# A change to a kernel

A Trainium2 kernel in raw Bass. Each change is traced through the code before it is run; then its result is given, and at the end why.

## The inputs

From the reference program:

~~~python
kernel_name = 'mk_early_fusion_d1_tok_img256_r4_0eaefa'
~~~

The reference program's inputs, by name, type and shape:

~~~text
x: float32 [16, 3, 224, 224]
txt: float32 [16, 32, 64]
L0_tok_W_embed: float32 [192, 64]
L0_tok_b_embed: float32 [64]
L0_tok_W_gcn: float32 [3, 64, 64]
L0_tok_b_gcn: float32 [3, 64]
L0_tok_W_out: float32 [64, 64]
L0_tok_b_out: float32 [64]
L0_tok_edge_index: int32 [2, 3024]
L0_attn_Wqkv: float32 [64, 192]
L0_attn_Wout: float32 [64, 64]
L0_attn_bout: float32 [64]
L0_attn_gamma: float32 [64]
L0_attn_beta: float32 [64]
L0_ffn_gate_w: float32 [64, 16]
L0_ffn_gate_b: float32 [16]
L0_ffn_w1: float32 [16, 64, 128]
L0_ffn_b1: float32 [16, 128]
L0_ffn_w2: float32 [16, 128, 64]
L0_ffn_b2: float32 [16, 64]
L0_ffn_gamma: float32 [64]
L0_ffn_beta: float32 [64]
~~~

## The kernel

This version passes the check below. Parts that the changes do not touch are left out, as marked.

~~~python
from contextlib import ExitStack
import math
import numpy as np
import concourse.bass as bass
from concourse import mybir
from concourse.alu_op_type import AluOpType as ALU
ACT = mybir.ActivationFunctionType
AX = mybir.AxisListType
F32 = mybir.dt.float32
F16 = mybir.dt.float16
BF16 = mybir.dt.bfloat16
I32 = mybir.dt.int32
GRID, PATCH, CH = 28, 8, 3
NODES = GRID * GRID
D = 64
TXT = 32
SEQ = NODES + TXT
IMAGES = 16
PAIRS = IMAGES // 2
HEADS, DH = 8, 8
TB = 112
NB = NODES // TB
TOK = SEQ // HEADS
NC = SEQ // TOK
LASTIMG = NODES - (NC - 1) * TOK
HALF = NODES // 2
RUN = PATCH // 2
KE = 2 * 2 * CH * PATCH
LAYERS = 3
EXPERTS, FF = 16, 128
GROUP = 4 * TOK
TMPS = 3
STEPS = 4 * EXPERTS
UNITS = STEPS // 2
PER = UNITS // 4
RING = 4
QUARTERS = UNITS // 2
TURNS = tuple(t for u in range(UNITS)
              for t in ((("unit", u), ("fold", (u // PER - 1) % 4)) if u % PER == 1 else (("unit", u),)))
REACH = GRID
EPS = 1e-5
SCALE = float(D) ** -0.5
TINY = 2.0 ** -60
HUGE = 3.0e38
def window(t):
    return max(0, TB * t - REACH), min(NODES, TB * (t + 1) + REACH)
GRAPH = (
# ... lines 48 to 53 left out
PIXELS = tuple(("pixels", "act", k, 40 + 3 * k) for k in range(2 * RUN))
ATTENTION = (
# ... lines 56 to 83 left out
WEIGHTS = (
# ... lines 85 to 89 left out
def build(nc, x, txt, W_embed, b_embed, W_gcn, b_gcn, W_out, b_out, edges, Wqkv, Wout, bout, ga, ba,
          gate_w, gate_b, w1, b1, w2, b2, gf, bf, c_ident, c_iota, c_mask, c_pos, gates_d, out):
    E = edges.shape[1]
    EP = 126
    EC = E // EP
    assert EP * EC == E
    with ExitStack() as ctx:
        def sb(name, shape, dt=F32):
            return ctx.enter_context(nc.sbuf_tensor(name, shape, dt))
        def sem(name):
            return ctx.enter_context(nc.semaphore(name))
        F = ctx.enter_context(nc.psum_tensor("front", [128, 4, 512], F32))
        T = ctx.enter_context(nc.psum_tensor("expert_ps", [128, 4, 512], F32))
        Z, O = T[:, 0:2], T[:, 2:4]
# ... lines 104 to 113 left out
        wk = sb("wk", [128, 128])
        wq = sb("wq", [128, 128])
        wv = sb("wv", [128, 128])
        wvT = sb("wvT", [128, 128])
        watt = sb("watt", [128, 128])
        wmean = sb("wmean", [128, 3])
        bg_rows = sb("bg_rows", [LAYERS, 2, D])
        bg = sb("bg", [128, LAYERS])
        btok = sb("btok", [TOK, D])
        batt = sb("batt", [TOK, D])
        ga_b = sb("ga_b", [TOK, D])
        ba_b = sb("ba_b", [TOK, D])
        gf_b = sb("gf_b", [TOK, D])
        bf_b = sb("bf_b", [TOK, D])
        gateb = sb("gateb", [TOK, EXPERTS])
        rev = sb("rev", [TOK, EXPERTS])
        mhalf = sb("mhalf", [128, 2 * NC])
        gw = sb("gw", [128, EXPERTS])
        gwr = sb("gwr", [128, 2, EXPERTS])
        gw3 = sb("gw3", [128, 3, EXPERTS], BF16)
        w1max = sb("w1max", [FF, EXPERTS])
        w1pow = sb("w1pow", [FF, EXPERTS])
        w1inv = sb("w1inv", [FF, EXPERTS])
        b1n = sb("b1n", [EXPERTS, FF])
        b1s = sb("b1s", [FF, EXPERTS])
        w2s = sb("w2s", [FF, EXPERTS, D])
        b2n = sb("b2n", [PER, 2 * D])
        b2p = sb("b2p", [128, PER])
        fold2 = sb("fold2", [128, D])
        adj = sb("adj", [TB, NB, NODES])
        eidx = sb("eidx", [EP, 2, EC], I32)
        ef = sb("ef", [EP, 2, EC])
        shared = [[sb("shared_0", [128, EC * NODES]), 0], [sb("shared_1", [128, 10216]), 0]]
        alone = []
        def carve(area, shape, dt=F32):
            n = int(np.prod(shape[1:])) * (4 if dt == F32 else 2) // 4
            v = area[0][0:shape[0], area[1]:area[1] + n]
            area[1] += n
            if dt != F32:
                v = v.bitcast(dt)
            names = "abcde"[:len(shape) - 1]
            return v.rearrange(f"p ({' '.join(names)}) -> p {' '.join(names)}", **dict(zip(names, shape[1:])))
        def over(shape, dt=F32):
            n = int(np.prod(shape[1:])) * (4 if dt == F32 else 2) // 4
            for area in shared:
                if area[1] + n <= area[0].shape[1]:
                    return carve(area, shape, dt)
            alone.append(sb(f"alone_{len(alone)}", shape, dt))
            return alone[-1]
# ... lines 163 to 173 left out
        ones16 = sb("ones16", [EP, TB], BF16)
        ones = sb("ones", [TB, TB])
        reach = sb("reach", [EP, EC + 1])
        far_max = sb("far_max", [1, 1])
# ... lines 178 to 183 left out
        X = over([TB, NB, 2 * D])
        H = over([128, NODES])
# ... lines 186 to 195 left out
        ET = over([128, NC, TOK])
# ... lines 197 to 204 left out
        lg = over([TOK, 2 * NC, EXPERTS])
        lg2 = over([TOK, 2 * NC, EXPERTS])
        hit = over([TOK, 2, 2 * NC, EXPERTS])
        ohot = over([TOK, 2, 2 * NC, EXPERTS])
        tv = sb("tv", [TOK, 10, 2 * NC])
# ... lines 210 to 212 left out
        x2T = over([128, 2, 2, SEQ], F16)
        gate = over([TOK, 4, 2, PER, 4])
        hid = over([FF, 4, GROUP])
        gb = over([2 * D, RING, 2, GROUP])
# ... lines 217 to 245 left out
        s_cen = sem("output_weights_centred")
        s_degs = sem("degree_sums")
        s_deg = sem("degrees")
        s_diag = sem("degree_diagonals")
        s_dsrc = sem("source_roots")
        s_ddiag = sem("roots_on_diagonals")
        s_dinv_ps = sem("roots_spread")
        s_dinv = sem("target_roots")
        s_reach = sem("edge_reach")
        s_reachT = sem("edge_reach_turned")
        s_far = sem("far_edges_known")
        s_cnt = sem("edge_counts")
        s_adj = sem("adjacency")
        s_half = sem("exponent_set")
        s_b2 = sem("expert_biases_turned")
        s_fold2 = sem("fold_matrix_set")
        counts = {
            "x_in": 192, "pixels": 2 * RUN, "txt_in": 32, "embedded": 2, "mixed": 4, "nodes": 6,
            "aggregated": 6, "graph": 6, "tokens_ps": 2, "tokens": 3, "stat": 7, "centred": 2, "squared": 3,
            "variance": 3, "rstd": 3, "normed": 3, "x1_turned": 2, "x1T_ready": 2, "keys_ps": 1, "kmax": 1,
            "kexp": 1, "keys_turned": 2, "keys_ready": 2, "kx_ps": 1, "kx_ready": 1, "kq_ps": 1, "kq_ready": 2,
            "vkq_ps": 1, "vkq_ready": 1, "heads_ps": 2, "heads_a": 1, "heads_b": 1, "heads_turned": 2,
            "zT_ready": 2, "attn_ps": 2, "attn": 2, "gam": 1, "hbeta": 1, "hres": 1, "x2_parts": 2, "x2_turned": 2, "x2T_ready": 2,
            "logits_ps": 2, "top2": 16, "top2b": 1, "top2_exp": 1, "gates": 5, "gates_turned": 1, "gates_ready": 1, "gates_out": 16,
            "hidden_ps": STEPS, "hidden": STEPS, "spread_0": 128, "spread_1": 128, "spread_2": 128, "spread_3": 128,
            "outputs_ps": UNITS, "gated": UNITS, "added": UNITS - 4,
            "fold_ps": 4, "summed": 4, "f_stat": 2, "f_squared": 2, "f_variance": 2, "f_rstd": 2,
            "f_normed": 2, "f_gamma": 2, "f_beta": 1, "final": 2, "stored": 32,
        }
        sems = {k: sem("s_" + k) for k in counts}
        def after(eng, name, p, k):
            v = p * counts[name] + k
            if isinstance(v, int) and v <= 0:
                return
            eng.wait_ge(sems[name], v)
        def bc(ap, n):
            return ap.unsqueeze(2).to_broadcast([ap.shape[0], ap.shape[1], n])
        def rows(ap, g):
            return ap.unsqueeze(1).to_broadcast([ap.shape[0], g, ap.shape[1]])
        def flat(ap):
            return ap.rearrange("p c b d -> p (c b) d")
        def bank16(i):
            return F[:, i, :].bitcast(F16)
        block = ctx.enter_context(nc.Block())
        @block.sync
        def _(sp):
            def row_bc(dst, src, n):
                return sp.dma_start(dst[0:TOK, :], src.partition_broadcast(TOK))
# ... lines 294 to 296 left out
            def load_image_part(p, part):
                sh, b, c = part // 6, part // 3 % 2, part % 3
                src = x[bass.ds(2 * p + b, 1)].rearrange("o c (i h) w -> (o c) h i w", h=PATCH)
                r = PATCH * (CH * (2 * sh + b) + c)
                sp.dma_start(xt[r:r + PATCH, :, 0:GRID * PATCH - RUN * sh], src[c, :, :, RUN * sh:]
                             ).then_inc(sems["x_in"], 16)
# ... lines 303 to 331 left out
            def load_text(p):
                after(sp, "hbeta", p, 0)
                after(sp, "centred", p, 1 - 2)
                for b in range(2):
                    sp.dma_start(hL[LASTIMG:TOK, NC - 1, b, :], txt[bass.ds(2 * p + b, 1)].rearrange("o t d -> (o t) d")
                                 ).then_inc(sems["txt_in"], 16)
            def store(p, b):
                after(sp, "final", p, b + 1)
                sp.dma_start(out[bass.ds(2 * p + b, 1)].rearrange("o (c t) d -> (o t) c d", t=TOK), fin[:, b]
                             ).then_inc(sems["stored"], 16)
            def spread(p, par, k):
                if k < RING:
                    after(sp, "gated", p - 1, UNITS - 2 * RING + 2 * k + 2)
                else:
                    after(sp, "gated", p, 2 * (k - RING) + 2)
                g, u = k // 4, 2 * (k % 4)
                for e in range(2):
                    r = 64 * (g % 2) + 32 * e + 4 * u
                    src = gates_d[par, g // 2, r:r + 8].rearrange("r t -> (r t)")
                    sp.dma_start(gb[D * e:D * (e + 1), k % RING].rearrange("p u t -> p (u t)"),
                                 src.partition_broadcast(D)).then_inc(sems[f"spread_{k % RING}"], 16)
            def body(ahead, front, par, ffn, fpar, tail, last=False):
# ... lines 354 to 367 left out
                if front is not None:
                    after(sp, "gates_ready", front, 1)
                    sp.dma_start(gates_d[par].rearrange("b r t -> r b t"), gT[:]).then_inc(sems["gates_out"], 16)
                    after(sp, "gates_out", front, 16)
                    for k in range(RING):
# ... lines 373 to 381 left out
            def put(steps, step, n, p, par):
                for what, where, idx, slot in steps:
                    if where == name and slot == n:
                        step(what, idx, p, par)
# ... lines 386 to 407 left out
        NW = 2 * 7 + 8
        @block.tensor
        def _(pe):
            mm, tr = pe.matmul, pe.transpose
            def embed(p, idx):
                after(pe, "pixels", p, RUN * (idx + 1))
                if idx == 0:
                    after(pe, "tokens", p, 0)
                for t in range(4 * idx, min(4 * idx + 4, NB)):
                    for w in range(RUN):
                        m = mm(F[0:TB, idx, 128 * (t % 4):128 * (t % 4 + 1)], px[:, w, TB * t:TB * (t + 1)],
                               wemb[:, w, :], start=(w == 0), stop=(w == RUN - 1))
                m.then_inc(sems["embedded"], 1)
# ... lines 421 to 453 left out
            def count(q, t, n0, n1, inc):
                if q >= 4:
                    pe.wait_ge(s_adj, inc * (q - 3))
                bank = (Z if q % 4 < 2 else O)[0:TB, q % 2, :]
                s0, s1 = max(n0, TB * t), min(n1, TB * (t + 1))
                for j in range(EC):
                    m = mm(bank[:, 0:n1 - n0], hot[:, 0, j, TB * t:TB * (t + 1)], hot[:, 1, j, n0:n1],
                           start=(j == 0), stop=(j == EC - 1), skip_group_check=True)
                    if j == 0 and s0 < s1:
                        mm(bank[:, s0 - n0:s1 - n0], identb[:], identb[:, s0 - TB * t:s1 - TB * t],
                           start=False, stop=False, skip_group_check=True)
                m.then_inc(s_cnt, inc)
# ... lines 466 to 476 left out
            tr(F[:, 3, 320:336], b1n[:], ident[0:EXPERTS, 0:EXPERTS])
            tr(F[:, 3, 336:336 + PER], b2n[:], ident[0:PER, 0:PER]).then_inc(s_turn, 1)
            def setup_step(what, idx, p, par):
                if what == "w1_turn":
                    pe.wait_ge(s_adj, 2 * NB)
                    for e in range(EXPERTS):
                        t = tr(Z[:, e // 8, D * (e % 8):D * (e % 8 + 1)], w1n[:, e, :], ident[0:D, 0:D])
                    t.then_inc(s_w1t, 1)
                elif what == "w1_back":
                    pe.wait_ge(s_w1c, 6)
                    for e in range(EXPERTS):
                        dst = (O if idx == 0 else Z)[:, e // 8, :].bitcast(F16)
                        t = tr(dst[:, FF * (e % 8):FF * (e % 8 + 1)], w1T[:, idx, e].rearrange("f u k -> f (u k)"),
                               ident16[:])
                    t.then_inc(s_w1p, 1)
            def front_step(what, idx, p, par):
# ... lines 493 to 544 left out
                elif what == "kx":
                    after(pe, "keys_ready", p, 2)
                    for c in range(NC):
                        m = mm(F[:, 2, 0:128], x1[:, c].rearrange("p b d -> p (b d)"), Ek[:, c, :],
                               start=(c == 0), stop=(c == NC - 1))
                    m.then_inc(sems["kx_ps"], 1)
                elif what == "kq":
                    after(pe, "kx_ready", p, 1)
                    mm(F[:, 3, 0:128], kx[:], wq[:], start=True, stop=True).then_inc(sems["kq_ps"], 1)
                elif what == "vkq":
                    after(pe, "kq_ready", p, 2)
                    mm(F[:, 2, 0:128], wvT[:], kq[:], start=True, stop=True).then_inc(sems["vkq_ps"], 1)
                elif what == "heads":
                    after(pe, "vkq_ready", p, 1)
                    for t in range(NC):
                        m = mm(F[0:TOK, 2 + t // 4, 128 * (t % 4):128 * (t % 4 + 1)], x1T[:, t, :], vkq[:],
                               start=True, stop=True)
                        if t % 4 == 3:
                            m.then_inc(sems["heads_ps"], 1)
# ... lines 564 to 571 left out
                elif what == "attn_out":
# ... lines 573 to 575 left out
                    for hp in range(HEADS):
                        m = mm(F[0:TOK, 2 + hp // 4, 128 * (hp % 4):128 * (hp % 4 + 1)], zT[:, hp, :], watt[:],
                               start=True, stop=True)
                        if hp % 4 == 3:
                            m.then_inc(sems["attn_ps"], 1)
                elif what == "x2_turn":
                    after(pe, "x2_parts", p, 2)
                    for b in range(2):
                        for c in range(NC):
                            t = tr(bank16(2 + b)[:, TOK * c:TOK * (c + 1)], x2s[:, c, b].rearrange("p u d -> p (u d)"),
                                   ident16[0:TOK, 0:TOK])
                        t.then_inc(sems["x2_turned"], 1)
                elif what == "logits":
                    after(pe, "x2T_ready", p, 2)
                    if isinstance(p, int) and p == 0:
                        pe.wait_ge(s_gw, 5)
                    for b in range(2):
                        for c in range(NC):
                            m = mm(F[0:TOK, 2 + b, 48 * c:48 * (c + 1)], x2T[:, par, b, TOK * c:TOK * (c + 1)],
                                   gw3[:].rearrange("p u e -> p (u e)"), start=True, stop=True)
                        m.then_inc(sems["logits_ps"], 1)
                elif what == "gates_turn":
                    after(pe, "gates", p, 5)
                    for b in range(2):
                        t = tr(F[:, 2, TOK * b:TOK * (b + 1)],
                               gate[:, 2 * b:2 * b + 2].rearrange("p h e u c -> p (h e u c)"), ident[0:TOK, 0:TOK])
                    t.then_inc(sems["gates_turned"], 1)
            def hidden(p, par, n):
                g, e = divmod(n, EXPERTS)
                if n == 0:
                    after(pe, "x2T_ready", p, 2)
                    if isinstance(p, int) and p == 0:
                        pe.wait_ge(s_w1s, 2)
                after(pe, "hidden", p, n - 1)
                for part in range(2):
                    m = mm(Z[:, n % 2, 0:GROUP], w1s[:, part, e, :],
                           x2T[:, par, g // 2, GROUP * (g % 2):GROUP * (g % 2 + 1)],
                           start=(part == 0), stop=(part == 1))
                m.then_inc(sems["hidden_ps"], 1)
            def bank_free(p, turn):
                kind, k = TURNS[(turn - 2) % len(TURNS)]
                q = p if turn >= 2 else p - 1
                if kind == "unit":
                    after(pe, "gated", q, k + 1)
                else:
                    after(pe, "summed", q - 1 if k == 3 else q, k + 1)
            def ffn_step(p, par, n):
                if n == 0:
                    hidden(p, par, 0)
                    hidden(p, par, 1)
                if n + 2 < STEPS:
                    hidden(p, par, n + 2)
                if n % 2 == 0:
                    return
                u = n // 2
                g, ep = divmod(u, PER)
                turn = TURNS.index(("unit", u))
                bank_free(p, turn)
                after(pe, "hidden", p, n + 1)
                for c in range(4):
                    for e in range(2):
                        m = mm(O[D * e:D * (e + 1), turn % 2, TOK * c:TOK * (c + 1)], w2s[:, 2 * ep + e, :],
                               hid[:, (n - 1 + e) % 4, TOK * c:TOK * (c + 1)], start=True, stop=True)
                m.then_inc(sems["outputs_ps"], 1)
            def final_step(what, g, p, par):
                if what == "fold":
                    turn = TURNS.index(("fold", g))
                    if isinstance(p, int) and p == 0 and g == 0:
                        pe.wait_ge(s_fold2, 2)
                    after(pe, "added", p, 7 * (g + 1))
                    if not (isinstance(p, int) and p == PAIRS - 1 and g == 3):
                        bank_free(p if g < 3 else p + 1, turn)
                    for c in range(4):
                        m = mm(O[0:TOK, turn % 2, D * c:D * (c + 1)], acc[:, g % 2, TOK * c:TOK * (c + 1)], fold2[:],
                               start=True, stop=True)
                    m.then_inc(sems["fold_ps"], 1)
            run(pe, "pe", front_step, ffn_step, final_step, setup_step)
        @block.scalar
        def _(act):
# ... lines 655 to 664 left out
            def pixels(p, k):
                idx, w = divmod(k, RUN)
                if k == 0:
                    after(act, "x_in", p, 192)
                if w == 0:
                    after(act, "embedded", p, idx - 1)
                n = slice(4 * TB * idx, min(4 * TB * (idx + 1), NODES))
                act.copy(px[:, w, n], xt[:].rearrange("p i (j w) -> p w (i j)", w=PATCH)[:, w, n]
                         ).then_inc(sems["pixels"], 1)
# ... lines 674 to 679 left out
            def setup_step(what, idx, p, par):
                if what == "w1_out":
                    act.wait_ge(s_w1p, idx + 1)
                    act.copy(w1s[:, idx].rearrange("p (h e) f -> p h (e f)", h=2), (Z if idx else O)[:].bitcast(F16)
                             ).then_inc(s_w1s, 1)
            def front_step(what, idx, p, par):
# ... lines 686 to 709 left out
                             F[0:TOK, 3, :].rearrange("p (t h e) -> p t h e", t=4, e=DH)).then_inc(sems["heads_b"], 1)
                elif what == "heads_turned":
                    for h in range(2):
                        after(act, "heads_turned", p, h + 1)
                        act.copy(zT[:, 4 * h:4 * h + 4, :].rearrange("p c t -> p (c t)"), F[:, 2 + h, 0:GROUP]
                                 ).then_inc(sems["zT_ready"], 1)
                elif what == "x2_copy":
                    for b in range(2):
                        after(act, "x2_turned", p, b + 1)
                        act.copy(x2T[:, par, b, :], bank16(2 + b)[:, 0:SEQ]).then_inc(sems["x2T_ready"], 1)
                elif what == "gates_copy":
                    after(act, "gates_turned", p, 1)
                    after(act, "gates_out", p, 0)
                    act.copy(gT[:].rearrange("p b t -> p (b t)"), F[:, 2, 0:2 * TOK]).then_inc(sems["gates_ready"], 1)
                elif what == "top2_exp":
                    after(act, "top2", p, 10)
                    act.activation(tv[:, 5], tv[:, 4], ACT.Exp).then_inc(sems["top2_exp"], 1)
            def ffn_step(p, par, n):
                if isinstance(p, int) and p == 0 and n == 0:
                    act.wait_ge(s_wcopy, 4)
                after(act, "hidden_ps", p, n + 1)
                after(act, "outputs_ps", p, n // 2 - 1)
                act.activation(hid[:, n % 4, :], Z[:, n % 2, 0:GROUP], ACT.Relu,
                               bias=b1s[:, n % EXPERTS:n % EXPERTS + 1]).then_inc(sems["hidden"], 1)
            def final_step(what, b, p, par):
                if what == "f_square":
                    after(act, "summed", p, 2 * b + 2)
                    after(act, "stored", p, 0)
                    act.activation(fin[:, b], fxc[:, b], ACT.Square).then_inc(sems["f_squared"], 1)
            run(act, "act", front_step, ffn_step, final_step, setup_step)
        @block.vector
        def _(dve):
            tt, ts, cp = dve.tensor_tensor, dve.tensor_scalar, dve.tensor_copy
            dve.wait_ge(s_edge, 16)
            cp(ef[:], eidx[:]).then_inc(s_ef, 1)
            dve.wait_ge(s_const, 32)
            cp(iota16[:], iota).then_inc(s_ef, 1)
            cp(identb[:], ident[0:TB, 0:TB]).then_inc(s_ef, 1)
            cp(ident16[:], ident[:]).then_inc(s_ef, 1)
            dve.wait_ge(s_ef, 4)
            def one_hots(a, j0, j1):
                for j in range(j0, j1):
                    m = ts(hot[:, a, j, :], iota16[0:EP, :], ef[:, a, j:j + 1], None, ALU.is_equal)
                    if a == 1:
                        m.then_inc(s_dst, 1)
                return m
            one_hots(1, 0, EC)
            tt(reach[:, 0:EC], ef[:, 0, :], ef[:, 1, :], ALU.subtract).then_inc(s_reach, 1)
            dve.wait_ge(s_reach, 1)
            dve.tensor_reduce(reach[:, EC:EC + 1], reach[:, 0:EC], AX.X, ALU.max, apply_absolute_value=True
                              ).then_inc(s_reach, 1)
            one_hots(0, 0, 3)
            dve.wait_ge(s_degs, 1)
            for h, k in ((0, 4), (1, 3)):
                tt(ddiag[:, 4 * h:4 * h + k, :], O[0:TB, h, 0:TB * k].rearrange("p (t m) -> p t m", m=TB),
                   rows(ident[0:TB, 0:TB], k), ALU.mult).then_inc(s_diag, 1)
            dve.wait_ge(s_diag, 2)
            dve.tensor_reduce(degc[:], ddiag, AX.X, ALU.add).then_inc(s_diag, 1)
            dve.wait_ge(s_diag, 3)
            ts(degc[:], degc[:], 1.0, None, ALU.add).then_inc(s_deg, 1)
            one_hots(0, 3, 12)
            dve.wait_ge(s_reachT, 1)
            dve.tensor_reduce(far_max[:], F[0:1, 2, 0:EP], AX.X, ALU.max).then_inc(s_reach, 1)
            dve.wait_ge(s_reach, 3)
            ts(far[:], far_max[:], float(REACH), None, ALU.is_gt).then_inc(s_far, 1)
            dve.wait_ge(s_dsrc, 1)
            tt(ddiag, rows(ident[0:TB, 0:TB], NB), bc(dsrc[:], TB), ALU.mult).then_inc(s_ddiag, 1)
            one_hots(0, 12, EC).then_inc(s_hot, 1)
            dve.wait_ge(s_far, 1)
            far_dve = dve.value_load(far[0:1, 0:1], min_val=0, max_val=1)
            dve.wait_ge(s_dinv, 2)
            def weigh(q, t, n0, n1, inc):
                dve.wait_ge(s_cnt, inc * (q + 1))
                dve.scalar_tensor_tensor(adj[:, t, n0:n1], (Z if q % 4 < 2 else O)[0:TB, q % 2, 0:n1 - n0],
                                         dsrc[:, t:t + 1], dinv[:, n0:n1], ALU.mult, ALU.mult).then_inc(s_adj, inc)
            with dve.If(far_dve):
                for q in range(2 * NB):
                    weigh(q, q // 2, HALF * (q % 2), HALF * (q % 2 + 1), 1)
            with dve.Else():
                for t in range(NB):
                    weigh(t, t, *window(t), 2)
            dve.wait_ge(s_turn, 1)
            cp(bg[:], F[:, 3, 0:LAYERS]).then_inc(s_wcopy, 1)
            cp(wvT[:], F[:, 3, 192:320]).then_inc(s_wcopy, 1)
            cp(b1s[:], F[:, 3, 320:336]).then_inc(s_wcopy, 1)
            cp(b2p[:], F[:, 3, 336:336 + PER]).then_inc(s_b2, 1)
            def setup_step(what, idx, p, par):
                if what == "fold_matrix":
                    tt(fold2[:], ident[:, 0:D], ident[:, D:], ALU.add).then_inc(s_fold2, 1)
                    dve.wait_ge(s_fold2, 1)
                    ts(fold2[:], fold2[:], -1.0 / D, None, ALU.add).then_inc(s_fold2, 1)
                elif what == "w1_max":
                    dve.wait_ge(s_w1t, 1)
                    for h in range(2):
                        dve.tensor_reduce(w1max[:, 8 * h:8 * h + 8], Z[:, h, :].rearrange("p (e k) -> p e k", k=D),
                                          AX.X, ALU.max, apply_absolute_value=True).then_inc(s_w1c, 1)
                    dve.wait_ge(s_w1c, 2)
                    ts(w1max[:], w1max[:], TINY, None, ALU.max).then_inc(s_w1c, 1)
                    dve.wait_ge(s_w1c, 3)
                    ts(w1pow[:].bitcast(I32), w1max[:].bitcast(I32), 0x7F800000, None, ALU.bitwise_and
                       ).then_inc(s_w1c, 1)
                    dve.wait_ge(s_w1c, 4)
                    dve.reciprocal(w1inv[:], w1pow[:]).then_inc(s_inv, 1)
                elif what == "w1_scale":
                    dve.wait_ge(s_inv, 1)
                    dve.wait_ge(s_wcopy, 3)
                    tt(b1s[:], b1s[:], w1inv[:], ALU.mult).then_inc(s_wcopy, 1)
                    for h in range(2):
                        m = tt(w1sc[:, 8 * h:8 * h + 8, :], Z[:, h, :].rearrange("p (e k) -> p e k", k=D),
                               bc(w1inv[:, 8 * h:8 * h + 8], D), ALU.mult)
                    m.then_inc(s_w1c, 1)
                elif what == "w2_scale":
                    tt(w2s[:], w2s[:], bc(w1pow[:], D), ALU.mult)
                elif what == "w1_hi":
                    dve.wait_ge(s_w1c, 5)
                    for u in range(2):
                        m = cp(w1T[:, 0, :, u, :], w1sc[:])
                    m.then_inc(s_w1hi, 1)
                elif what == "w1_lo":
                    dve.wait_ge(s_w1hi, 1)
                    m = tt(w1T[:, 1, :, idx, :], w1sc[:], w1T[:, 0, :, idx, :], ALU.subtract)
                    if idx == 1:
                        m.then_inc(s_w1c, 1)
                elif what == "gate_parts":
                    cp(gw3[:, 0, :], gw[:]).then_inc(s_gw, 1)
                    dve.wait_ge(s_gw, 1)
                    tt(gwr[:, 0, :], gw[:], gw3[:, 0, :], ALU.subtract).then_inc(s_gw, 1)
                    dve.wait_ge(s_gw, 2)
                    cp(gw3[:, 1, :], gwr[:, 0, :]).then_inc(s_gw, 1)
                    dve.wait_ge(s_gw, 3)
                    tt(gwr[:, 1, :], gwr[:, 0, :], gw3[:, 1, :], ALU.subtract).then_inc(s_gw, 1)
                    dve.wait_ge(s_gw, 4)
                    cp(gw3[:, 2, :], gwr[:, 1, :]).then_inc(s_gw, 1)
                elif what == "centre":
                    dve.tensor_reduce(wmean[:, 0:2], watt[:].rearrange("p (b d) -> p b d", b=2), AX.X, ALU.add
                                      ).then_inc(s_cen, 1)
                    dve.tensor_reduce(wmean[0:TOK, 2:3], batt[:], AX.X, ALU.add).then_inc(s_cen, 1)
                    dve.wait_ge(s_cen, 2)
                    ts(wmean[:, 0:2], wmean[:, 0:2], -1.0 / D, None, ALU.mult).then_inc(s_cen, 1)
                    ts(wmean[0:TOK, 2:3], wmean[0:TOK, 2:3], -1.0 / D, None, ALU.mult).then_inc(s_cen, 1)
                    dve.wait_ge(s_cen, 4)
                    tt(watt[:].rearrange("p (b d) -> p b d", b=2), watt[:].rearrange("p (b d) -> p b d", b=2),
                       bc(wmean[:, 0:2], D), ALU.add).then_inc(s_cen, 1)
                    ts(batt[:], batt[:], wmean[0:TOK, 2:3], None, ALU.add).then_inc(s_cen, 1)
            STAT0 = (0, 1, 4)
            def ln_sum(src, stats, groups, pre):
                dve.tensor_reduce(stats[:, 0, 0:groups], src, AX.X, ALU.add).then_inc(sems[pre + "stat"], 1)
            def ln_sub(src, dst_c, stats, groups, p, n0, pre):
                after(dve, pre + "stat", p, n0 + 1)
                ts(stats[:, 1, 0:groups], stats[:, 0, 0:groups], -1.0 / D, None, ALU.mult
                   ).then_inc(sems[pre + "stat"], 1)
                after(dve, pre + "stat", p, n0 + 2)
                tt(dst_c, src, bc(stats[:, 1, 0:groups], D), ALU.add).then_inc(sems[pre + "centred"], 1)
            def ln_var(sqv, stats, groups, p, k, n0, pre):
                after(dve, pre + "squared", p, k + 1)
                dve.tensor_reduce(stats[:, 2, 0:groups], sqv, AX.X, ALU.add).then_inc(sems[pre + "stat"], 1)
                after(dve, pre + "stat", p, n0 + 3)
                ts(stats[:, 3, 0:groups], stats[:, 2, 0:groups], 1.0 / D, EPS, ALU.mult, ALU.add
                   ).then_inc(sems[pre + "variance"], 1)
            def front_step(what, idx, p, par):
                if what == "node_copy":
                    for h, (t0, t1) in enumerate(((0, 4), (4, 7))):
# ... lines 872 to 880 left out
                        else:
                            after(dve, "mixed", p, 2 * idx + h - 1)
                            after(dve, "aggregated", p, 2 * idx)
                            cp(dst, ps).then_inc(sems["nodes"], 1)
                elif what == "tokens_copy":
                    after(dve, "tokens_ps", p, 2)
# ... lines 887 to 894 left out
                    tt(hL[0:LASTIMG, 7], F[0:LASTIMG, 1, 384:512].rearrange("p (c d) -> p c d", d=D),
                       bt[0:LASTIMG, 0:2], ALU.add).then_inc(sems["tokens"], 1)
                elif what in ("ln_sum", "ln_sub"):
                    src = (flat(hL[:]), None, flat(hres[:, par]))[idx]
# ... lines 899 to 905 left out
                elif what == "ln_apply":
# ... lines 907 to 912 left out
                    dst = (flat(x1[:]), flat(yn[:]), flat(x2[:, par]))[idx]
                    tt(dst, src, bc(st[:, idx, 4], D), ALU.mult).then_inc(sems["normed"], 1)
                elif what == "keys_max":
                    after(dve, "keys_ps", p, 1)
                    dve.tensor_reduce(kneg[:], F[:, 2:4, 0:GROUP], AX.XY, ALU.max, negate=True
                                      ).then_inc(sems["kmax"], 1)
                elif what == "keys_copy":
                    for h in range(2):
                        after(dve, "keys_turned", p, h + 1)
                        cp(Ek[:, 4 * h:4 * h + 4, :].rearrange("p c f -> p (c f)"), F[0:TOK, 2 + h, :]
                           ).then_inc(sems["keys_ready"], 1)
                elif what == "kx_copy":
                    after(dve, "kx_ps", p, 1)
                    cp(kx[:], F[:, 2, 0:128]).then_inc(sems["kx_ready"], 1)
                elif what == "kq_mask":
                    dve.reciprocal(kinv[:], ksum[:]).then_inc(sems["kq_ready"], 1)
                    after(dve, "kq_ready", p, 1)
                    after(dve, "kq_ps", p, 1)
                    dve.scalar_tensor_tensor(kq[:], F[:, 3, 0:128], kinv[:], mask[:], ALU.mult, ALU.mult
                                             ).then_inc(sems["kq_ready"], 1)
                elif what == "vkq_copy":
                    after(dve, "vkq_ps", p, 1)
                    cp(vkq[:], F[:, 2, 0:128]).then_inc(sems["vkq_ready"], 1)
                elif what == "heads_copy":
                    after(dve, "heads_ps", p, 1)
                    cp(zh[:, :, 0:4, :].rearrange("p h t e -> p t h e"),
                       F[0:TOK, 2, :].rearrange("p (t h e) -> p t h e", t=4, e=DH)).then_inc(sems["heads_a"], 1)
                elif what == "attn_bias":
                    if isinstance(p, int) and p == 0:
                        dve.wait_ge(s_cen, 6)
                    for b in range(2):
                        after(dve, "attn_ps", p, b + 1)
                        tt(xc[:].rearrange("p (c b) d -> p c b d", b=2)[:, :, b, :], F[0:TOK, 2 + b, :].rearrange("p (c d) -> p c d", d=D), rows(batt[:], NC),
                           ALU.add).then_inc(sems["attn"], 1)
                elif what == "res_gamma":
                    after(dve, "attn", p, 2)
                    tt(flat(yn[:]), xc[:], rows(ga_b[:], 2 * NC), ALU.mult).then_inc(sems["gam"], 1)
                elif what == "res_beta":
                    after(dve, "normed", p, 2)
                    after(dve, "hbeta", p, 1)
                    after(dve, "final", p - 2, 2)
                    tt(flat(hres[:, par]), flat(yn[:]), flat(hb[:]), ALU.add).then_inc(sems["hres"], 1)
                elif what == "x2_hi":
                    after(dve, "normed", p, 3)
                    cp(x2s[:, :, :, 0, :], x2[:, par]).then_inc(sems["x2_parts"], 1)
                elif what == "x2_lo":
                    v = x2[:, par]
                    after(dve, "x2_parts", p, 1)
                    tt(x2s[:, :, :, 1, :], v, x2s[:, :, :, 0, :], ALU.subtract).then_inc(sems["x2_parts"], 1)
                elif what == "top2_sum":
                    for b in range(2):
                        after(dve, "logits_ps", p, b + 1)
                        dve.tensor_reduce(lg[:, NC * b:NC * (b + 1), :],
                                          F[0:TOK, 2 + b, 0:48 * NC].rearrange("p (c u e) -> p c e u", u=3, e=EXPERTS),
                                          AX.X, ALU.add).then_inc(sems["top2"], 1)
                    after(dve, "top2", p, 2)
                    tt(lg[:], lg[:], rows(gateb[:], 2 * NC), ALU.add).then_inc(sems["top2"], 1)
                elif what == "top2_a":
                    after(dve, "top2", p, 3)
                    top(lg, 0, p, 3)
                elif what == "top2_b":
                    dve.scalar_tensor_tensor(lg2[:], ohot[:, 0], -HUGE, lg[:], ALU.mult, ALU.add
                                             ).then_inc(sems["top2"], 1)
                    after(dve, "top2", p, 8)
                    dve.tensor_reduce(tv[:, 1], lg2[:], AX.X, ALU.max).then_inc(sems["top2"], 1)
                    after(dve, "top2", p, 9)
                    tt(tv[:, 4], tv[:, 1], tv[:, 0], ALU.subtract).then_inc(sems["top2"], 1)
                elif what == "top2_c":
                    tt(hit[:, 1], lg2[:], bc(tv[:, 1], EXPERTS), ALU.is_equal).then_inc(sems["top2"], 1)
                    after(dve, "top2", p, 11)
                    tt(hit[:, 1], hit[:, 1], rows(rev[:], 2 * NC), ALU.mult).then_inc(sems["top2"], 1)
                    after(dve, "top2", p, 12)
                    dve.tensor_reduce(tv[:, 3], hit[:, 1], AX.X, ALU.max).then_inc(sems["top2"], 1)
                    after(dve, "top2", p, 13)
                    tt(ohot[:, 1], hit[:, 1], bc(tv[:, 3], EXPERTS), ALU.is_equal).then_inc(sems["top2"], 1)
                elif what == "top2_d":
                    after(dve, "top2_exp", p, 1)
                    ts(tv[:, 6], tv[:, 5], 1.0, None, ALU.add).then_inc(sems["top2"], 1)
                    after(dve, "top2", p, 15)
                    dve.reciprocal(tv[:, 7], tv[:, 6]).then_inc(sems["top2"], 1)
                    after(dve, "top2", p, 16)
                    tt(tv[:, 8], tv[:, 5], tv[:, 7], ALU.mult).then_inc(sems["gates"], 1)
                    tt(hit[:, 0], ohot[:, 0], bc(tv[:, 7], EXPERTS), ALU.mult).then_inc(sems["gates"], 1)
                    after(dve, "gates", p, 2)
                    tt(hit[:, 1], ohot[:, 1], bc(tv[:, 8], EXPERTS), ALU.mult).then_inc(sems["gates"], 1)
                    after(dve, "gates", p, 3)
                    parts = hit[:].rearrange("p k (g c) (u e) -> p k g c u e", c=4, e=2)
                    for e in range(2):
                        tt(gate[:, :, e].rearrange("p g u c -> p g c u"), parts[:, 0, :, :, :, e], parts[:, 1, :, :, :, e],
                           ALU.add).then_inc(sems["gates"], 1)
            def top(src, k, p, n0):
                dve.tensor_reduce(tv[:, k], src[:], AX.X, ALU.max).then_inc(sems["top2"], 1)
                after(dve, "top2", p, n0 + 1)
                tt(hit[:, k], src[:], bc(tv[:, k], EXPERTS), ALU.is_equal).then_inc(sems["top2"], 1)
                after(dve, "top2", p, n0 + 2)
                tt(hit[:, k], hit[:, k], rows(rev[:], 2 * NC), ALU.mult).then_inc(sems["top2"], 1)
                after(dve, "top2", p, n0 + 3)
                dve.tensor_reduce(tv[:, 2 + k], hit[:, k], AX.X, ALU.max).then_inc(sems["top2b"], 1)
                after(dve, "top2b", p, 1)
                tt(ohot[:, k], hit[:, k], bc(tv[:, 2 + k], EXPERTS), ALU.is_equal).then_inc(sems["top2"], 1)
                after(dve, "top2", p, n0 + 4)
            def ffn_step(p, par, n):
                if n % 2 == 1:
                    u = n // 2
                    g, ep = divmod(u, PER)
                    turn = TURNS.index(("unit", u))
                    k = u // 2
                    after(dve, f"spread_{k % RING}", p, 32 * (k // RING + 1))
                    after(dve, "outputs_ps", p, u + 1)
                    if ep == 0:
                        after(dve, "fold_ps", p, g - 1)
                        dst = acc[:, g % 2]
                    else:
                        after(dve, "added", p, max(7 * g + ep - TMPS, 0))
                        dst = tmp[:, (7 * g + ep) % TMPS]
                    if isinstance(p, int) and p == 0 and u == 0:
                        dve.wait_ge(s_b2, 1)
                    dve.scalar_tensor_tensor(dst, O[:, turn % 2, 0:GROUP], b2p[:, ep:ep + 1], gb[:, k % RING, u % 2, :],
                                             ALU.add, ALU.mult).then_inc(sems["gated"], 1)
            def final_step(what, b, p, par):
                if what == "f_add":
# ... lines 1034 to 1038 left out
                    tt(fxc[:, g // 2, h, :], O[0:TOK, turn % 2, 0:4 * D].rearrange("p (c d) -> p c d", d=D),
                       x2[:, par, h, g // 2, :], ALU.add).then_inc(sems["summed"], 1)
                elif what == "f_var":
                    ln_var(fin[:, b], fst, NC, p, b, b - 2, "f_")
                elif what == "f_gamma":
                    after(dve, "f_squared", p, b + 1)
                    tt(fxc[:, b], fxc[:, b], rows(gf_b[:], NC), ALU.mult).then_inc(sems["f_gamma"], 1)
                elif what == "f_apply":
                    after(dve, "f_gamma", p, b + 1)
                    after(dve, "f_rstd", p, b + 1)
                    tt(fxc[:, b], fxc[:, b], bc(fst[:, 4, 0:NC], D), ALU.mult).then_inc(sems["f_normed"], 1)
                elif what == "f_residual":
                    after(dve, "f_normed", p, b + 1)
                    after(dve, "f_beta", p, 1)
                    tt(fin[:, b], fxc[:, b], hres[:, par, :, b, :], ALU.add).then_inc(sems["final"], 1)
            run(dve, "dve", front_step, ffn_step, final_step, setup_step)
        @block.gpsimd
        def _(pool):
            tt = pool.tensor_tensor
            pool.memset(ones16[:], 1.0).then_inc(s_oned, 1)
            for w in (wemb, wg, wtok, wk, wq, wv, watt):
                m = pool.memset(w[:], 0.0)
            m.then_inc(s_wz, 1)
            pool.memset(ones[:], 1.0).then_inc(s_oned, 1)
            pool.memset(mhalf[:], -0.5).then_inc(s_half, 1)
            for e in range(EXPERTS):
                m = pool.memset(rev[:, e:e + 1], float(EXPERTS - e))
            m.then_inc(s_half, 1)
            pool.wait_ge(s_half, 2)
            pool.wait_ge(s_deg, 1)
            tt(dsrc[:], degc[:], mhalf[0:TB, 0:NB], ALU.pow).then_inc(s_dsrc, 1)
            pool.wait_ge(s_w, 16 * NW)
            def front_step(what, idx, p, par):
                if what == "ln_rstd":
                    after(pool, "variance", p, idx + 1)
                    tt(st[:, idx, 4], st[:, idx, 3], mhalf[0:TOK, 0:2 * NC], ALU.pow).then_inc(sems["rstd"], 1)
                elif what == "f_beta":
                    after(pool, "centred", p, 2)
                    tt(flat(hres[:, par]), flat(hres[:, par]), rows(bf_b[:], 2 * NC), ALU.add
                       ).then_inc(sems["f_beta"], 1)
                elif what == "hbeta":
                    if idx == 0:
                        after(pool, "tokens", p, 3)
                        after(pool, "hres", p, 0)
                        tt(flat(hb[:]), flat(hL[:]), rows(ba_b[:], 2 * NC), ALU.add).then_inc(sems["hbeta"], 1)
            def ffn_step(p, par, n):
                if n % 2 == 1:
                    u = n // 2
                    g, ep = divmod(u, PER)
                    if ep:
                        after(pool, "gated", p, u + 1)
                        after(pool, "added", p, 7 * g + ep - 1)
                        tt(acc[:, g % 2], acc[:, g % 2], tmp[:, (7 * g + ep) % TMPS], ALU.add
                           ).then_inc(sems["added"], 1)
            def final_step(what, b, p, par):
                if what == "f_rstd":
                    after(pool, "f_variance", p, b + 1)
                    tt(fst[:, 4, 0:NC], fst[:, 3, 0:NC], mhalf[0:TOK, 0:NC], ALU.pow).then_inc(sems["f_rstd"], 1)
            run(pool, "pool", front_step, ffn_step, final_step)
def constants():
    pos = np.arange(NODES, dtype=np.float32)[:, None]
# ... lines 1100 to 1110 left out
_INS = ["x", "txt", "L0_tok_W_embed", "L0_tok_b_embed", "L0_tok_W_gcn", "L0_tok_b_gcn", "L0_tok_W_out",
# ... lines 1112 to 1114 left out
def kernel(**inputs):
# ... lines 1116 to 1119 left out
    for name in _INS:
        a = np.ascontiguousarray(inputs[name])
        arrays["in_" + name] = a
        args.append(nc.dram_tensor("in_" + name, a.shape, mybir.dt.from_np(a.dtype), kind="ExternalInput").ap())
    for name, a in constants().items():
        arrays["const_" + name] = a
        args.append(nc.dram_tensor("const_" + name, a.shape, mybir.dt.from_np(a.dtype), kind="ExternalInput").ap())
    out = nc.dram_tensor("out_0", (IMAGES, SEQ, D), F32, kind="ExternalOutput").ap()
    gates_d = nc.dram_tensor("gates_d", (2, 2, 128, TOK), F32, kind="Internal").ap()
# ... lines 1129 to 1132 left out
~~~

## The check

Each version is built for the chip and then run in the instruction-level simulator with its race detector on. The run must end, and the outputs must be finite and agree with the reference within bounds. A version can fail by a data race, a semaphore race, a deadlock, NaN or inf, wrong values, a read of memory that it has not written, or a refusal by the build. The simulator fills memory that was never written with NaN and refuses most reads of bytes that still belong to an earlier tile.

## Change 1, to the kernel above

~~~diff
--- before.py
+++ after.py
@@ -126,6 +126,7 @@
         gf_b = sb("gf_b", [TOK, D])
         bf_b = sb("bf_b", [TOK, D])
         gateb = sb("gateb", [TOK, EXPERTS])
+        gbias = sb("gbias", [TB, NC, EXPERTS])
         rev = sb("rev", [TOK, EXPERTS])
         mhalf = sb("mhalf", [128, 2 * NC])
         gw = sb("gw", [128, EXPERTS])
@@ -258,6 +259,7 @@
         s_adj = sem("adjacency")
         s_half = sem("exponent_set")
         s_b2 = sem("expert_biases_turned")
+        s_gbias = sem("gate_bias_row_set")
         s_fold2 = sem("fold_matrix_set")
         counts = {
             "x_in": 192, "pixels": 2 * RUN, "txt_in": 32, "embedded": 2, "mixed": 4, "nodes": 6,
@@ -266,7 +268,7 @@
             "kexp": 1, "keys_turned": 2, "keys_ready": 2, "kx_ps": 1, "kx_ready": 1, "kq_ps": 1, "kq_ready": 2,
             "vkq_ps": 1, "vkq_ready": 1, "heads_ps": 2, "heads_a": 1, "heads_b": 1, "heads_turned": 2,
             "zT_ready": 2, "attn_ps": 2, "attn": 2, "gam": 1, "hbeta": 1, "hres": 1, "x2_parts": 2, "x2_turned": 2, "x2T_ready": 2,
-            "logits_ps": 2, "top2": 16, "top2b": 1, "top2_exp": 1, "gates": 5, "gates_turned": 1, "gates_ready": 1, "gates_out": 16,
+            "logits_ps": 2, "top2": 15, "top2b": 1, "top2_exp": 1, "gates": 4, "gates_turned": 1, "gates_ready": 1, "gates_out": 16,
             "hidden_ps": STEPS, "hidden": STEPS, "spread_0": 128, "spread_1": 128, "spread_2": 128, "spread_3": 128,
             "outputs_ps": UNITS, "gated": UNITS, "added": UNITS - 4,
             "fold_ps": 4, "summed": 4, "f_stat": 2, "f_squared": 2, "f_variance": 2, "f_rstd": 2,
@@ -589,13 +591,16 @@
                     after(pe, "x2T_ready", p, 2)
                     if isinstance(p, int) and p == 0:
                         pe.wait_ge(s_gw, 5)
+                        pe.wait_ge(s_gbias, 1)
                     for b in range(2):
+                        parts = F[0:TOK, 2 + b, :].rearrange("p (c u) -> p c u", c=NC)
+                        mm(parts[:, :, 48:64], ones[:, 0:TOK], gbias[:].rearrange("p c e -> p (c e)"), start=True, stop=True)
                         for c in range(NC):
-                            m = mm(F[0:TOK, 2 + b, 48 * c:48 * (c + 1)], x2T[:, par, b, TOK * c:TOK * (c + 1)],
+                            m = mm(parts[:, c, 0:48], x2T[:, par, b, TOK * c:TOK * (c + 1)],
                                    gw3[:].rearrange("p u e -> p (u e)"), start=True, stop=True)
                         m.then_inc(sems["logits_ps"], 1)
                 elif what == "gates_turn":
-                    after(pe, "gates", p, 5)
+                    after(pe, "gates", p, 4)
                     for b in range(2):
                         t = tr(F[:, 2, TOK * b:TOK * (b + 1)],
                                gate[:, 2 * b:2 * b + 2].rearrange("p h e u c -> p (h e u c)"), ident[0:TOK, 0:TOK])
@@ -722,7 +727,7 @@
                     after(act, "gates_out", p, 0)
                     act.copy(gT[:].rearrange("p b t -> p (b t)"), F[:, 2, 0:2 * TOK]).then_inc(sems["gates_ready"], 1)
                 elif what == "top2_exp":
-                    after(act, "top2", p, 10)
+                    after(act, "top2", p, 9)
                     act.activation(tv[:, 5], tv[:, 4], ACT.Exp).then_inc(sems["top2_exp"], 1)
             def ffn_step(p, par, n):
                 if isinstance(p, int) and p == 0 and n == 0:
@@ -795,6 +800,8 @@
             cp(b2p[:], F[:, 3, 336:336 + PER]).then_inc(s_b2, 1)
             def setup_step(what, idx, p, par):
                 if what == "fold_matrix":
+                    dve.wait_ge(s_half, 3)
+                    cp(gbias[0:1, :, :], rows(gateb[0:1, :], NC)).then_inc(s_gbias, 1)
                     tt(fold2[:], ident[:, 0:D], ident[:, D:], ALU.add).then_inc(s_fold2, 1)
                     dve.wait_ge(s_fold2, 1)
                     ts(fold2[:], fold2[:], -1.0 / D, None, ALU.add).then_inc(s_fold2, 1)
@@ -963,43 +970,41 @@
                     for b in range(2):
                         after(dve, "logits_ps", p, b + 1)
                         dve.tensor_reduce(lg[:, NC * b:NC * (b + 1), :],
-                                          F[0:TOK, 2 + b, 0:48 * NC].rearrange("p (c u e) -> p c e u", u=3, e=EXPERTS),
+                                          F[0:TOK, 2 + b, :].rearrange("p (c u e) -> p c e u", u=4, e=EXPERTS),
                                           AX.X, ALU.add).then_inc(sems["top2"], 1)
+                elif what == "top2_a":
                     after(dve, "top2", p, 2)
-                    tt(lg[:], lg[:], rows(gateb[:], 2 * NC), ALU.add).then_inc(sems["top2"], 1)
-                elif what == "top2_a":
-                    after(dve, "top2", p, 3)
-                    top(lg, 0, p, 3)
+                    top(lg, 0, p, 2)
                 elif what == "top2_b":
                     dve.scalar_tensor_tensor(lg2[:], ohot[:, 0], -HUGE, lg[:], ALU.mult, ALU.add
                                              ).then_inc(sems["top2"], 1)
+                    after(dve, "top2", p, 7)
+                    dve.tensor_reduce(tv[:, 1], lg2[:], AX.X, ALU.max).then_inc(sems["top2"], 1)
                     after(dve, "top2", p, 8)
-                    dve.tensor_reduce(tv[:, 1], lg2[:], AX.X, ALU.max).then_inc(sems["top2"], 1)
-                    after(dve, "top2", p, 9)
                     tt(tv[:, 4], tv[:, 1], tv[:, 0], ALU.subtract).then_inc(sems["top2"], 1)
                 elif what == "top2_c":
                     tt(hit[:, 1], lg2[:], bc(tv[:, 1], EXPERTS), ALU.is_equal).then_inc(sems["top2"], 1)
+                    after(dve, "top2", p, 10)
+                    tt(hit[:, 1], hit[:, 1], rows(rev[:], 2 * NC), ALU.mult).then_inc(sems["top2"], 1)
                     after(dve, "top2", p, 11)
-                    tt(hit[:, 1], hit[:, 1], rows(rev[:], 2 * NC), ALU.mult).then_inc(sems["top2"], 1)
+                    dve.tensor_reduce(tv[:, 3], hit[:, 1], AX.X, ALU.max).then_inc(sems["top2"], 1)
                     after(dve, "top2", p, 12)
-                    dve.tensor_reduce(tv[:, 3], hit[:, 1], AX.X, ALU.max).then_inc(sems["top2"], 1)
-                    after(dve, "top2", p, 13)
                     tt(ohot[:, 1], hit[:, 1], bc(tv[:, 3], EXPERTS), ALU.is_equal).then_inc(sems["top2"], 1)
                 elif what == "top2_d":
                     after(dve, "top2_exp", p, 1)
                     ts(tv[:, 6], tv[:, 5], 1.0, None, ALU.add).then_inc(sems["top2"], 1)
+                    tt(hit[:, 1], ohot[:, 1], bc(tv[:, 5], EXPERTS), ALU.mult).then_inc(sems["gates"], 1)
+                    after(dve, "top2", p, 14)
+                    dve.reciprocal(tv[:, 7], tv[:, 6]).then_inc(sems["top2"], 1)
+                    after(dve, "gates", p, 1)
+                    tt(hit[:, 0], ohot[:, 0], hit[:, 1], ALU.add).then_inc(sems["gates"], 1)
                     after(dve, "top2", p, 15)
-                    dve.reciprocal(tv[:, 7], tv[:, 6]).then_inc(sems["top2"], 1)
-                    after(dve, "top2", p, 16)
-                    tt(tv[:, 8], tv[:, 5], tv[:, 7], ALU.mult).then_inc(sems["gates"], 1)
-                    tt(hit[:, 0], ohot[:, 0], bc(tv[:, 7], EXPERTS), ALU.mult).then_inc(sems["gates"], 1)
                     after(dve, "gates", p, 2)
-                    tt(hit[:, 1], ohot[:, 1], bc(tv[:, 8], EXPERTS), ALU.mult).then_inc(sems["gates"], 1)
-                    after(dve, "gates", p, 3)
-                    parts = hit[:].rearrange("p k (g c) (u e) -> p k g c u e", c=4, e=2)
+                    both = hit[:, 0].rearrange("p (g c) (u e) -> p g c u e", c=4, e=2)
+                    share = tv[:, 7].rearrange("p (g c) -> p g c", c=4).unsqueeze(3).to_broadcast([TOK, 4, 4, PER])
                     for e in range(2):
-                        tt(gate[:, :, e].rearrange("p g u c -> p g c u"), parts[:, 0, :, :, :, e], parts[:, 1, :, :, :, e],
-                           ALU.add).then_inc(sems["gates"], 1)
+                        tt(gate[:, :, e].rearrange("p g u c -> p g c u"), both[:, :, :, :, e], share, ALU.mult
+                           ).then_inc(sems["gates"], 1)
             def top(src, k, p, n0):
                 dve.tensor_reduce(tv[:, k], src[:], AX.X, ALU.max).then_inc(sems["top2"], 1)
                 after(dve, "top2", p, n0 + 1)
@@ -1061,10 +1066,11 @@
             m.then_inc(s_wz, 1)
             pool.memset(ones[:], 1.0).then_inc(s_oned, 1)
             pool.memset(mhalf[:], -0.5).then_inc(s_half, 1)
+            pool.memset(gbias[:], 0.0).then_inc(s_half, 1)
             for e in range(EXPERTS):
                 m = pool.memset(rev[:, e:e + 1], float(EXPERTS - e))
             m.then_inc(s_half, 1)
-            pool.wait_ge(s_half, 2)
+            pool.wait_ge(s_half, 3)
             pool.wait_ge(s_deg, 1)
             tt(dsrc[:], degc[:], mhalf[0:TB, 0:NB], ALU.pow).then_inc(s_dsrc, 1)
             pool.wait_ge(s_w, 16 * NW)
~~~

### Trace

1. The diff, in order.
   - SBUF gains `gbias` [112, 8, 16] F32, and a semaphore `s_gbias` is added.
   - `counts`: `top2` goes from 16 to 15, `gates` from 5 to 4.
   - PE `logits`: an extra wait on `s_gbias`, a ones-by-`gbias` matmul into columns 48:64 of each 64-wide group of F banks 2 and 3, and the logits moved to a pitch of 64. `gates_turn` waits for 4.
   - ACT `top2_exp` waits for `top2` 9.
   - DVE `fold_matrix`: a wait on `s_half` 3 and a copy of `gateb` row 0 into `gbias`.
   - DVE `top2_*`: the reduction takes four terms, the bias add is gone, the counts are renumbered, and `top2_d` is rewritten.
   - Pool: a memset of `gbias`, and the `s_half` wait becomes 3.

2. Sizes. SEQ = 784 + 32 = 816, TOK = 102, NC = 8, PER = 32 // 4 = 8. `gbias` costs 8 · 16 · 4 = 512 bytes per partition, a small growth. One added semaphore is also small.

3. Is the new matmul well formed? `ones[:, 0:TOK]` is [112, 102], `gbias` viewed flat is [112, 128], and the output `parts[:, :, 48:64]` is [102, 8, 16], 128 columns. Both operands are F32 in SBUF, and the output is fp32 in one 2 KiB bank. Row 0 of `gbias` holds the bias and rows 1 to 111 hold zero, so each output row receives the bias eight times. The strided output costs speed only: the Trainium skill's PSUM page treats non-contiguous patterns as a slowdown and describes strided outputs setting bits on the columns they address.

4. Do the later `start=True` matmuls erase the bias? For c = 0 the output is columns 0:48, for c = 4 columns 256:304, for c = 7 columns 448:496. The bias columns are 48:64, 304:320 and 496:512 there, so they are disjoint. The PSUM page says a first matmul clears written bits over the bank, not data, and nothing accumulates afterwards. The reduction view `(c u e)` with u = 4 covers 8 · 4 · 16 = 512 columns, all written by these nine matmuls. The increment is on the last of them, and PE matmuls complete in order. Closed.

5. Are banks 2 and 3 free when the bias matmul writes? `after(pe, "x2T_ready", p, 2)` precedes it, and those increments come from the ACT copies that read both banks. The later `gates_turn` write to bank 2 waits for `gates` 4, which follows the DVE reductions. Closed.

6. Who writes `gbias` before PE reads it? Pool clears it and increments `s_half`. The three `s_half` increments are `mhalf`, `gbias` and the last `rev` memset, so 3 means all. DVE waits for 3, copies row 0, and increments `s_gbias`; PE waits for 1 at p = 0. `rows(gateb[0:1, :], NC)` is [1, 8, 16], matching the destination.

7. Is `gateb` loaded by then? The DMA and its semaphore are in left-out lines. `centre` and `gate_parts` also read weights on DVE without a local wait, and DVE has already passed `s_turn`, set after PE's weight transposes. Whether that orders `gateb` is not printed. Likewise the slot of `fold_matrix` is in left-out `WEIGHTS`: if it came after `top2_sum` of pair 0, PE would wait for ever. Neither can be decided from the printed lines.

8. Renumbered `top2`. The two reductions give 1 and 2. `top(lg, 0, p, 2)`: maximum 3, equality 4, product 5, one-hot 6, each waited for. `top2_b`: `lg2` 7, `tv[:, 1]` 8, `tv[:, 4]` 9; ACT waits for 9. `top2_c`: 10, 11, 12, and `ohot[:, 1]` is 13. `top2_d`: `tv[:, 6]` 14, reciprocal 15. The total is 15, matching `counts`. `gates`: `hit[:, 1]` 1, `hit[:, 0]` 2, two `gate` writes 3 and 4. The counts are consistent.

9. Values in `top2_d`. `hit[:, 0]` becomes ohot0 + ohot1 · exp, then is multiplied by 1 / (1 + exp): the former gates up to rounding. `both[:, :, :, :, e]` is [102, 4, 4, 8] and `share` is [102, 4, 4, 8]; `gate[:, :, e]` rearranged matches. Closed.

10. Does each read in `top2_d` have its wait? The `hit[:, 0]` add waits for `gates` 1; its `ohot[:, 0]` was waited for at 6. The `gate` writes wait for `top2` 15 and `gates` 2. Another one is `tt(hit[:, 1], ohot[:, 1], bc(tv[:, 5], EXPERTS), ALU.mult)`. `tv[:, 5]` is covered by `top2_exp` 1. `ohot[:, 1]` is written by the last line of `top2_c`, whose increment takes `top2` to 13.

11. Which wait covers 13? The last wait in `top2_c` is for 12, placed before that write. `top2_d` opens with `after(dve, "top2_exp", p, 1)`, and ACT raised that after `top2` 9, which says nothing of 13. Then `ts(tv[:, 6], ...)` is issued, then the read. `after(dve, "top2", p, 14)` stands one line below the read. Formerly both one-hot products stood below the wait for 16, so the move took the read out from under its cover.

12. Does same-engine order close it? The Trainium skill's Vector engine page states that the drain does not make a same-engine read after write safe. It also says one intervening DVE op removed the staleness it measured, and `ts` is one such op here. That is a measurement on silicon, not a semaphore edge, and a detector that goes by semaphores has no edge from this write to this read. The surrounding code waits for every other such pair, including `top2` 12 and `gates` 1. A step placed between `top2_c` and `top2_d` could wait on a later DVE increment and supply the edge; those slots are left out.

13. Weighing. Values, counts, PSUM columns and `gbias` ordering hold. The unordered access found in print is the write of `ohot[:, 1]` at `top2` 13 against its read before the wait for 14. The placement questions of step 7 are only possible. The forecast is a data race on `ohot[:, 1]`, with some chance that an unseen intermediate wait orders it.

Verdict before the run: it fails with a data race (chance of passing: 27 in 100).

### Result

The version failed with a data race.

~~~text
RaceCondition: Single-core race (core 0)
READ(shared_0) without proper synchronization with prior op WRITE(shared_0) which is DVE instruction #157, but this READ is only synchronized with DVE instructions through #156.
Prior Instruction I-9866 : DVE TensorTensor wait:S[s_top2]>=12 out=[dt.float32@shared_0_set+14192:[[18816, 102], [1, 256]]] in=[dt.float32@shared_0_set+13680:[[18816, 102], [1, 256]], dt.float32@tv_set+48:[[160, 102], [1, 16], [0, 16]]] op=AluOpType.is_equal  update:S[s_top2]++1
Current Instruction I-9869 : DVE TensorTensor out=[dt.float32@shared_0_set+13680:[[18816, 102], [1, 256]]] in=[dt.float32@shared_0_set+14192:[[18816, 102], [1, 256]], dt.float32@tv_set+80:[[160, 102], [1, 16], [0, 16]]] op=AluOpType.mult  update:S[s_gates]++1
~~~

## Trying a fix

Steps 10 and 11 found this: I-9866, DVE instruction #157, writes `ohot[:, 1]` and raises `s_top2` to 13, while I-9869 reads it synchronized only through #156. A wait for 13 at the head of `top2_d` supplies the edge before count 14 is issued.

~~~diff
--- before.py
+++ after.py
@@ -993,4 +993,5 @@
                 elif what == "top2_d":
                     after(dve, "top2_exp", p, 1)
+                    after(dve, "top2", p, 13)
                     ts(tv[:, 6], tv[:, 5], 1.0, None, ALU.add).then_inc(sems["top2"], 1)
                     tt(hit[:, 1], ohot[:, 1], bc(tv[:, 5], EXPERTS), ALU.mult).then_inc(sems["gates"], 1)
~~~

The wait for `top2` 13 covers the write of `ohot[:, 1]` and that write's read of `hit[:, 1]`, before either is touched. It adds no increment, so the totals 15 and 4 stand, and count 13 needs only DVE work already issued, so it cannot deadlock. A later fault could still be hidden, such as a left-out wait involving `gbias` or `gateb`. The printed chains otherwise hold, so passing is likely. Chance of passing: 86 in 100.

The patched version passed the check.

The pass confirms that a wait for 13 gives the missing edge and that the check finds no further fault behind it; the patched version was not run on a chip. The patch cures the fault and keeps the whole change. Standing above `ts(tv[:, 6], ...)`, which does not use `ohot[:, 1]`, the wait also orders that `ts` after the one-hot write, which the pair does not need. One line lower it should order the pair too, since count 14 comes after count 13 on the same engine.

## Why change 1 failed

The deciding rule is in the message: a DVE access must be synchronized with the earlier write, also when that write is DVE's own. The Trainium skill's Vector engine page agrees that the drain does not make a same-engine read after write safe, and says that AWS's compiler treats such a pair as needing a semaphore. Before the change, both products with `ohot` stood below `after(dve, "top2", p, 16)`, which covered the write.

For the chip the case is unclear: that page measured that one intervening DVE op removes the staleness, and the `ts` stands here, but it gives no guarantee. This pair on a chip: not run.

The trace in hindsight. The forecast was right. Step 11 decided it, step 10 had singled out the read, and step 12 refused to let program order close it; these three hold. The sizes (816, 102, 8, 512 bytes) and the counts 15 and 4 recount correctly.

The failing run settles step 12's doubt: no step placed between `top2_c` and `top2_d` supplied an edge. Step 7's doubts about loading `gateb` and the slot of `fold_matrix` rested on left-out lines; the patched version passes with both unchanged, so neither fails the check. Steps 3 to 6 and 9 found no fault, and that pass agrees.

To carry over. When a DVE instruction is moved above a wait, list every operand's last writer and the earlier readers of what it overwrites, and find a wait that reaches their increments, or for DVE's own work an explicit drain, before the new position; a wait on another engine's result covers only that engine's own work up to that result and what it had itself waited for.
